# A change to a kernel

A Trainium2 kernel in raw Bass. Each change is traced through the code before it is run; then its result is given, and at the end why.

## The inputs

From the reference program:

~~~python
kernel_name = 'mk_decoder_preln_d2_seqx_r8_d2a8e2'
~~~

The reference program's inputs, by name, type and shape:

~~~text
x: float32 [16, 128, 128]
ctx_512: float32 [16, 120, 64]
L0_attn_W_in: float32 [128, 512]
L0_attn_W_delta: float32 [256, 256]
L0_attn_b_delta: float32 [256]
L0_attn_W_B: float32 [256, 16]
L0_attn_W_C: float32 [256, 16]
L0_attn_A_log: float32 [256, 16]
L0_attn_D_param: float32 [256]
L0_attn_W_out: float32 [256, 128]
L0_xattn_Wq: float32 [128, 128]
L0_xattn_bq: float32 [128]
L0_xattn_Wk: float32 [64, 128]
L0_xattn_bk: float32 [128]
L0_xattn_Wv: float32 [64, 128]
L0_xattn_bv: float32 [128]
L0_ffn_w_router: float32 [128, 8]
L0_ffn_w1: float32 [8, 128, 256]
L0_ffn_w3: float32 [8, 128, 256]
L0_ffn_w2: float32 [8, 256, 128]
L0_ffn_sw1: float32 [128, 256]
L0_ffn_sw3: float32 [128, 256]
L0_ffn_sw2: float32 [256, 128]
L1_attn_omega: float32 [1, 1, 256]
L1_attn_Win: float32 [512, 128]
L1_attn_Wl: float32 [256, 256]
L1_attn_bl: float32 [256]
L1_attn_Wv: float32 [256, 256]
L1_attn_bv: float32 [256]
L1_attn_Wout: float32 [128, 256]
L1_xattn_Wq: float32 [128, 128]
L1_xattn_bq: float32 [128]
L1_xattn_Wk: float32 [64, 128]
L1_xattn_bk: float32 [128]
L1_xattn_Wv: float32 [64, 128]
L1_xattn_bv: float32 [128]
L1_xattn_Wo: float32 [128, 128]
L1_xattn_bo: float32 [128]
L1_ffn_gate_wi: float32 [128, 512]
L1_ffn_gate_bi: float32 [512]
L1_ffn_gate_wo: float32 [512, 128]
L1_ffn_gate_bo: float32 [128]
L1_ffn_exp_wi: float32 [8, 128, 512]
L1_ffn_exp_bi: float32 [8, 512]
L1_ffn_exp_wo: float32 [8, 512, 128]
L1_ffn_exp_bo: float32 [8, 128]
~~~

## The kernel

This version passes the check below. Parts that the changes do not touch are left out, as marked.

~~~python
import numpy as np
import concourse.bass as bass
from concourse import mybir
from contextlib import ExitStack
F32 = mybir.dt.float32
BF16 = mybir.dt.bfloat16
F32R = mybir.dt.float32r
ALU = mybir.AluOpType
ACT = mybir.ActivationFunctionType
AX = mybir.AxisListType
P = 128
B, T, D = 16, 128, 128
N = B * T
GB = 4
NG = B // GB
GT = GB * T
DI = 256
HI = DI // P
NS = 16
LK, DC = 120, 64
E = 8
H0 = 256
M0 = H0 // P
# ... lines 24 to 33 left out
NC = T // C4
KG = GB * NC
SPAN = 8
NSPAN = NC // SPAN
DRIVE = 4
# ... lines 39 to 44 stand in the diff
        def sb(name, shape, dt=F32):
            return ctx.enter_context(nc.sbuf_tensor(name, shape, dt))
        def sem(name):
            return ctx.enter_context(nc.semaphore(name))
        ps = ctx.enter_context(nc.psum_tensor("ps", [P, 8, GT], F32))
        X = sb("X", [P, B, D])
# ... lines 51 to 63 left out
        negA = sb("negA", [P, HI, NS])
# ... lines 65 to 69 left out
        coef = sb("coef", [P, 4, HI])
# ... lines 71 to 74 left out
        for name, shape in (
            ("W_in", [P, 4, P]), ("W_delta", [P, HI, DI]), ("b_delta", [P, HI]), ("W_BC", [P, HI, 2 * NS]),
            ("A_log", [P, HI, NS]), ("D_param", [P, HI]), ("W_out", [P, HI, D]),
            ("Wq0", [P, P]), ("bq0", [P, 1]), ("Wk0", [DC + 1, P]), ("Wv0", [DC + 1, P]), ("ctxT", [DC + 1, B, LK]),
            ("router0", [P, E]),
            ("omega", [P, HI]), ("Win1", [P, 4, P]), ("Wl", [P, HI, DI]), ("bl", [P, HI]), ("Wv", [P, HI, DI]),
            ("bv", [P, HI]), ("Wout1", [P, HI, D]),
            ("Wq1", [P, P]), ("bq1", [P, 1]), ("Wk1", [DC + 1, P]), ("Wv1", [DC + 1, P]), ("Wo1", [P, P]),
            ("bo1", [1, P]),
            ("gate_wi", [P, M1, P]), ("gate_bi", [P, M1]), ("gate_wo", [P, M1, D]), ("gate_bo", [1, D]),
# ... lines 85 to 87 left out
        ew0 = sb("ew0", [P, 2, 3, M0 * P])
        with nc.sbuf_tensor("R", [P, 4, 2, 2 * GT], F32) as R:
            pass
        sb("over_R0", [P, 2, 2 * GT])
        xhl = sb("xhl", [P, 2, N], F32R)
        whl = sb("whl", [P, 2, 2, GT], F32R)
        with nc.sbuf_tensor("G", [P, 6, HI, N], F32) as G:
# ... lines 95 to 97 left out
        kz = sb("kz", [P, 2, 2, HQ * LK], F32R)
        ew1 = R[:, 0, :, :].rearrange("p s (w n) -> p s w n", w=2)
        S = {}
        for name in (
            "x_in0", "x_in1", "x_in2", "x_in3", "w_win", "w_mamba", "w_ctx", "w_lru", "w_att", "w_gate", "w_e0a", "w_e0b", "w_e1a", "w_e1b", "out_sent",
            "const", "const_rest", "dve_step", "act_step", "pool_step",
            "ln_stats", "ln_scale", "ln_xn_a", "ln_xn_b", "ln_tr", "ln_xnT", "ln_lo", "w_upper", "w_split",
            "in_mm", "in_silu", "dl_mm", "delta", "column0", "du", "bc_mm", "bc_split",
            "diag_ready", "b_bcast", "c_bcast", "decay", "b_copied", "drive", "scanned", "hc", "hc_pool", "c_copied", "y_acc", "y_gated", "a_out", "a_res",
            "q_mm", "q_ev", "k_mm", "k_ev", "v_mm", "v_ev", "sc_mm", "sc_max", "sc_exp", "pt_mm", "pt_ev", "pv_mm", "pv_res",
# ... lines 108 to 115 left out
            "up1_mm", "act1", "hid1", "down1", "res1", "coef_done", "coef_sp", "omega_sp",
# ... lines 117 to 121 left out
            def __call__(self, ins):
                self.n += 1
                ins.then_inc(self.s, 1)
                self.eng.wait_ge(self.s, self.n)
        block = ctx.enter_context(nc.Block())
# ... lines 127 to 132 stand in the diff
            else:
                eng.wait_ge(S["hc"], n_dve(i))
        SPLIT = (0, 2, 3, 5)
        PARTS = ((0, 0), (0, 1), (1, 0))
        ln_bank = lambda i, g: g + 4 * (i in (2, 5))
        wslot = lambda n: (n + 1) % 2
        N_E0, N_WIN1, N_GATE, N_E1 = 1, E + 2, E + 3, E + 4
        gcols = lambda g: slice(g * GT, (g + 1) * GT)
        gb = lambda g: slice(g * GB, (g + 1) * GB)
# ... lines 142 to 156 stand in the diff
        hidr = G[:, 4, :, :].rearrange("p h (s n) -> p (h s) n", n=2 * GT)
        pair = G[:, 5, 0, :].rearrange("p (k b e f) -> p k b e f", k=2, b=B, e=E)
        gl = G[:, 3, 0, :].rearrange("p (b d) -> p b d", b=B)
        top = G[:, 3, 1, 0:B * 8].rearrange("p (b k) -> p b k", b=B)
        cwT = G[0:E, 5, 1, :].rearrange("p (b t) -> p b t", b=B)
        xi, z1, lam, vv, nb, ww = (GBUF(i) for i in range(6))
# ... lines 163 to 188 left out
        def y_out(g, h):
            if h == 0:
                return r0[:, gcols(g)]
            return (R[:, 2, 0, :] if g < 2 else R[:, 3, 1, :])[:, g % 2 * GT:(g % 2 + 1) * GT]
# ... lines 193 to 199 left out
        khl = R[:, 2:4, :, :].rearrange("p i s n -> p i (s n)")[:, :, 0:B * LK].rearrange("p i (b k) -> p i b k", b=B)
        v1S = G[:, 1, 0, :].rearrange("p (b d) -> p b d", b=B)
        p1 = G[:, 2, 0, 0:NH * LK].rearrange("p (h k) -> p h k", h=NH)
        e1 = G[:, 2, 1, 0:NH * LK].rearrange("p (h k) -> p h k", h=NH)
        eT = G[:, 3, :, :].rearrange("p s (h q) -> p s h q", h=NH)
        vz = G[:, 4, 0, 0:2 * HQ * P].rearrange("p (s j c) -> p s j c", s=2, j=HQ)
        oT = G[:, 4, 1, 0:P]
        bo_b = G[:, 4, 1, P:2 * P]
        rsum = G[:, 4, 1, 2 * P:3 * P]
        omask = G[:, 4, 1, 3 * P:4 * P].rearrange("p (j m) -> p j m", j=HQ)
        def bank(i, n=1):
            return ps[:, i:i + n, :]
        by_position = lambda ap: ap.rearrange("p (b c i) -> p i c b", b=GB, i=C4)
        @block.sync
        def _(sp):
            for g in range(NG):
                sp.dma_start(X[:, gb(g), :], a["x"].rearrange("b t d -> t b d")[:, gb(g), :]).then_inc(S[f"x_in{g}"], 16)
# ... lines 217 to 226 left out
            load("w_ctx", (("ctxT", a["ctxT"]), ("Wq0", a["Wq0"]), ("bq0", a["bq0"]), ("Wk0", a["Wk0"]),
# ... lines 228 to 235 left out
            def expert0(slot, s, w1, w3, w2):
                sp.dma_start(ew0[:, slot, 0, :], w1).then_inc(S[s], 16)
                sp.dma_start(ew0[:, slot, 1, :], w3).then_inc(S[s], 16)
                sp.dma_start(ew0[:, slot, 2, :].rearrange("p (m n) -> p m n", m=M0), half(w2)).then_inc(S[s], 16)
# ... lines 240 to 255 left out
            for g in range(NG):
                sp.wait_ge(S["res1"], NG * (E - 1) + g + 1)
                sp.dma_start(out.rearrange("b t d -> t b d")[:, gb(g), :], X[:, gb(g), :]).then_inc(S["out_sent"], 16)
            sp.wait_ge(S["out_sent"], 16 * NG)
        @block.gpsimd
        def _(pool):
            step = Chain(pool, S["pool_step"])
            gp = nc.gpsimd
            def ln_scale(i, groups=range(NG)):
                for g in groups:
                    pool.wait_ge(S["ln_stats"], i * NG + g + 1)
                    step(gp.tensor_tensor(rstd[:, gb(g)], small[:, 0, gb(g)], mhalf[:, gb(g)], ALU.pow))
                    gp.tensor_tensor(shift[:, gb(g)], nmean[:, gb(g)], rstd[:, gb(g)], ALU.mult).then_inc(S["ln_scale"], 1)
# ... lines 269 to 275 left out
            ln_scale(0)
# ... lines 277 to 292 left out
            def drive(i):
                if i % NS == 0:
                    pool.wait_ge(S["du"], i // NS + 1)
                pool.wait_ge(S["b_copied"], i + 1)
                if i >= 3:
                    pool.wait_ge(S["scanned"], i - 2)
                gp.tensor_tensor(halves(dBu[i % 3]), duT[:, :, gcols(i // NS)],
                                 Bsb[:, i % 4:i % 4 + 1, :].broadcast_to([P, HI, GT]), ALU.mult).then_inc(S["drive"], 1)
            def pool_hc(i):
                k = n_pool(i) - 1
                pool.wait_ge(S["scanned"], i + 1)
# ... lines 304 to 306 left out
                gp.tensor_tensor(halves(hC[i % 3]), halves(hst[i % 3]),
                                 Csb[:, k % 2:k % 2 + 1, :].broadcast_to([P, HI, GT]), ALU.mult).then_inc(S["hc_pool"], 1)
            for i in range(3):
                drive(i)
            for i in range(NG * NS):
                if i + 3 < NG * NS:
                    drive(i + 3)
# ... lines 314 to 320 stand in the diff
                    pool.wait_ge(S["up_mm"], M0 * NG * (e - 1))
# ... lines 322 to 327 stand in the diff
            pool.wait_ge(S["w_lru"], 16 * 6)
            pool.wait_ge(S["up_mm"], M0 * NG * E)
            split(N_WIN1, w["Win1"][:].rearrange("p m n -> p (m n)"))
            ln_scale(3)
            pool.wait_ge(S["xz_ev"], 1)
            for g in range(NG):
# ... lines 334 to 336 left out
                if g == 1:
                    pool.wait_ge(S["xz_ev"], 4 * NG)
                    gp.memset(cp[:, 0:GT], 0.0)
                elif g >= 2:
                    pool.wait_ge(S["dots_mm"], 2 * g - 2)
                pool.wait_ge(S["nb_done"], g + 1)
                N = pos(nb, g)
# ... lines 344 to 360 left out
            def drive_of(q):
# ... lines 362 to 364 left out
                step(gp.tensor_tensor(d, d, sk.unsqueeze(1).broadcast_to([P, HI, C4 * NG, GB * DRIVE]), ALU.mult))
# ... lines 366 to 382 left out
            ln_scale(4)
# ... lines 384 to 388 left out
            def keys(b):
                if b >= 2:
                    pool.wait_ge(S["hs_mm"], 2 * (b - 1))
                for i in range(2):
                    ins = gp.tensor_tensor(kz[:, b % 2, i, :].rearrange("p (j k) -> p j k", j=HQ),
                                           khl[:, i, b, :].unsqueeze(1).broadcast_to([P, HQ, LK]),
                                           hmask[:].unsqueeze(2).broadcast_to([P, HQ, LK]), ALU.mult)
                ins.then_inc(S["kz_ready"], 1)
            pool.wait_ge(S["hk_lo"], NG)
            keys(0)
# ... lines 399 to 401 left out
            gp.tensor_tensor(X[:], X[:], bo_b.unsqueeze(1).broadcast_to([P, B, D]), ALU.add).then_inc(S["bo_add"], 1)
            for b in range(B):
                if b + 1 < B:
                    keys(b + 1)
                if b >= 2:
                    pool.wait_ge(S["hv_sum"], b - 1)
                for j in range(HQ):
                    ins = gp.tensor_copy(vz[0:LK, b % 2, j].rearrange("p (r i d) -> p r i d", r=4, i=HQ)[:, :, j, :],
                                         v1S[0:LK, b, :].rearrange("p (r i d) -> p r i d", r=4, i=HQ)[:, :, j, :])
                ins.then_inc(S["vz_ready"], 1)
                if b % GB == GB - 2 and b > GB:
                    ln_scale(5, (b // GB - 1,))
            pool.wait_ge(S["w_gate"], 16 * 6)
            split(N_GATE, w["gate_wi"][:].rearrange("p m n -> p (m n)"))
            def split_e1(e):
# ... lines 417 to 419 left out
                elif e == 1:
                    pool.wait_ge(S["gu_mm"], M1 * NG)
                split(N_E1 + e, ew1[:, e % 2, 0])
            ln_scale(5, (NG - 1,))
# ... lines 424 to 426 left out
        def _(act):
            sc = nc.scalar
            step = Chain(act, S["act_step"])
            def normalize(i, g):
                act.wait_ge(S["ln_scale"], i * NG + g + 1)
                for b in range(g * GB, g * GB + GB // 2):
                    ins = sc.activation(xn[:, b, :], X[:, b, :], ACT.Identity, scale=rstd[:, b:b + 1], bias=shift[:, b:b + 1])
                ins.then_inc(S["ln_xn_a"], 1)
            def copy_xnT(i, g):
                act.wait_ge(S["ln_tr"], i * NG + g + 1)
                src = bank(ln_bank(i, g))[:, 0, :]
                if i == 2:
                    sc.copy(xnT[:, gcols(g)], src)
                if i == 3:
                    sc.copy(row(xhl[:, 0], g).rearrange("p i (c b) -> p i c b", b=GB), by_position(src)).then_inc(S["ln_xnT"], 1)
                else:
                    sc.copy((xhl[:, 0] if i in SPLIT else xnT)[:, gcols(g)], src).then_inc(S["ln_xnT"], 1)
            def layer_norm(i):
                for g in range(NG + 1):
                    if g < NG:
                        normalize(i, g)
                    if g:
                        copy_xnT(i, g - 1)
            for g in range(NG):
                normalize(0, g)
                if 1 <= g < NG - 1:
                    copy_xnT(0, g - 1)
                if g == 0:
                    act.wait_ge(S["w_win"], 16)
                    sc.copy(whl[:, wslot(0), 0], w["W_in"][:].rearrange("p m n -> p (m n)")).then_inc(S["w_upper"], 1)
            act.wait_ge(S["w_mamba"], 16 * 7)
            step(sc.activation(negA[:].rearrange("p h n -> p (h n)"), w["A_log"][:].rearrange("p h n -> p (h n)"), ACT.Exp))
            sc.mul(negA[:].rearrange("p h n -> p (h n)"), negA[:].rearrange("p h n -> p (h n)"), -1.0)
            for g in range(NG):
                if g >= 1 and g + 1 < NG:
                    copy_xnT(0, g + 1)
                for m in range(4):
                    act.wait_ge(S["in_mm"], 4 * g + m + 1)
                    dst = uT if m < HI else zT
                    sc.activation(dst[:, m % HI, gcols(g)], bank(4 + m)[:, 0, :], ACT.Silu).then_inc(S["in_silu"], 1)
            def b_copy(i):
# ... lines 468 to 470 left out
                sc.copy(Bsb[:, i % 4, :], bank(4)[:, 0, :]).then_inc(S["b_copied"], 1)
            def c_copy(i):
                k = n_pool(i) - 1
                act.wait_ge(S["c_bcast"], i + 1)
# ... lines 475 to 480 stand in the diff
                    act.wait_ge(S["dl_mm"], HI * g + m + 1)
                    sc.activation(dT[:, m, gcols(g)], bank(2 * (g % 2) + m)[:, 0, :], ACT.Softplus,
                                  bias=w["b_delta"][:, m:m + 1]).then_inc(S["delta"], 1)
                    if g == NG - 1:
                        b_copy(m)
            for g in range(NG):
                act.wait_ge(S["delta"], HI * (g + 1))
                for n in range(NS):
                    i, j = g * NS + n, n % 2
                    if i >= 2:
                        act.wait_ge(S["scanned"], i - 1)
                    else:
                        act.wait_ge(S["column0"], i + 1)
                    for m in range(HI):
                        sc.activation(
                            bank(2 * j + m)[:, 0, :].rearrange("p (b t) -> p b t", b=GB)[:, :, 1:T],
                            dT[:, m, gcols(g)].rearrange("p (b t) -> p b t", b=GB)[:, :, 1:T], ACT.Exp,
                            scale=negA[:, m, n:n + 1]).then_inc(S["decay"], 1)
                    if i + 2 < NG * NS:
# ... lines 500 to 505 stand in the diff
            def keys_and_values(i, k_copy, v_copy):
                for g in range(NG):
                    normalize(i, g)
                    k_copy(g)
                    if g:
                        copy_xnT(i, g - 1)
# ... lines 512 to 534 stand in the diff
                    act.wait_ge(S["up_mm"], k + 1)
# ... lines 536 to 545 stand in the diff
                    copy_xnT(2, NG - 2 + i)
                if i == 3:
                    act.wait_ge(S["rt_sub"], 1)
                    sc.activation(router[:, 1, :, :], router[:, 0, :, :], ACT.Exp).then_inc(S["rt_exp"], 1)
            for g in range(NG):
                normalize(3, g)
                if g == NG - 2:
                    for c in range(NG - 1):
                        copy_xnT(3, c)
            act.wait_ge(S["coef_done"], 1)
            def xz_copy(g):
                for m in range(4):
                    act.wait_ge(S["xz_mm"], 4 * g + m + 1)
                    sc.copy(row((xi if m < HI else z1)[:, m % HI], g), mix(bank(4 + m)[:, 0, :])).then_inc(S["xz_ev"], 1)
            def carry_last(g):
                act.wait_ge(S["w_done"], g + 1)
                sc.copy(pos(wc, g)[:, :, 3], pos(ww, g)[:, :, 3]).then_inc(S["w3_done"], 1)
            def e_copy(g):
                act.wait_ge(S["dots_mm"], 2 * g + 2)
                sc.copy(row(cp, g)[:, 1:C4], e_psum(g).rearrange("p (i k) -> p i k", k=KG)).then_inc(S["e_ev"], 1)
            xz_copy(0)
            copy_xnT(3, NG - 1)
            xz_copy(1)
            for g in range(NG):
                for m in range(HI):
                    act.wait_ge(S["l_mm"], HI * g + m + 1)
                    sc.activation(row(lam[:, m], g), mix(bank(m)[:, 0, :]), ACT.Sigmoid, bias=w["bl"][:, m:m + 1])\
                        .then_inc(S["l_ev"], 1)
                for m in range(HI):
                    act.wait_ge(S["v2_mm"], HI * g + m + 1)
                    sc.activation(row(vv[:, m], g), mix(bank(2 - 2 * m)[:, 0, :]), ACT.Identity, bias=w["bv"][:, m:m + 1])\
# ... lines 577 to 580 left out
                sc.activation(sq[:, g % 2], pos(vv, g), ACT.Square).then_inc(S["sq_done"], 1)
                for m in range(HI):
                    act.wait_ge(S["l_ev"], HI * g + m + 1)
                    sc.activation(row(lam[:, m], g), row(lam[:, m], g), ACT.Exp, scale=coef[:, 2, m:m + 1])\
# ... lines 585 to 592 left out
            for m in range(HI):
                sc.activation(z1[:, m, :], z1[:, m, :], ACT.Silu).then_inc(S["z_silu"], 1)
            def last_local(c):
                if c >= 2:
                    act.wait_ge(S["r_h"], c - 1)
                sc.copy(ws[:, c % 2, :, :, C4 + 1].rearrange("p h (g b) -> p h g b", b=GB), ends(gl3, c)).then_inc(S["g3_in"], 1)
            def h_copy(r, q):
                act.wait_ge(S["h_read" if q == 0 else "h_done"], r + 1)
                for i in (2 * q, 2 * q + 1):
                    ins = sc.copy(parts(vv)[:, :, i, :, span_cols(r)], h_span(i))
                ins.then_inc(S["h_ev"], 1)
            for m in range(HI):
                sc.mul(w["Wout1"][:, m, :], w["Wout1"][:, m, :], -1.0).then_inc(S["z_silu"], 1)
# ... lines 606 to 608 left out
            for c in range(NC):
# ... lines 610 to 614 left out
                sc.copy(s_sb.rearrange("p (q k) -> p q k", k=KG)[:, :, GB * c:GB * c + GB],
# ... lines 616 to 628 left out
            def v1_copy(g):
                act.wait_ge(S["hv_mm"], g + 1)
                sc.copy(v1S[0:LK, gb(g), :], bank(4 + g)[0:LK, 0, :].rearrange("p (b d) -> p b d", b=GB)).then_inc(S["hv_ev"], 1)
# ... lines 632 to 634 left out
            sc.copy(bo_b, bank(0)[:, 0, 0:P]).then_inc(S["bo_ev"], 1)
            for g in range(NG):
                act.wait_ge(S["hq_mm"], g + 1)
                sc.activation(qhl[:, 0, gcols(g)], bank(4 + g)[:, 0, :], ACT.Identity, bias=w["bq1"][:, 0:1]).then_inc(S["hq_ev"], 1)
            for b in range(B):
                for q in range(2):
# ... lines 641 to 645 left out
                    sc.activation(e1[:, hh, :], p1[:, hh, :], ACT.Exp, scale=float(DK) ** -0.5).then_inc(S["hs_exp"], 1)
                    if b >= 2:
                        act.wait_ge(S["hd_mm"], b - 1)
                    for r in (2 * q, 2 * q + 1):
                        act.wait_ge(S["ht_mm"], 4 * b + r + 1)
                        sc.copy(eT[0:LK, b % 2, HQ * r:HQ * r + HQ, :].rearrange("p h q -> p (h q)"),
                                bank(4 + r % 2)[0:LK, 0, :]).then_inc(S["ht_ev"], 1)
# ... lines 653 to 678 left out
        def _(dve):
            v = nc.vector
            step = Chain(dve, S["dve_step"])
            def ln_stats(i, g):
                bs = range(g * GB, (g + 1) * GB)
                for b in bs:
                    ins = v.bn_stats(stats[:, b, :], X[:, b, :])
                step(ins)
                for b in bs:
                    ins = v.bn_aggr(mv[:, b, :], stats[:, b, :])
                step(ins)
                v.tensor_scalar(nmean[:, gb(g)], mv[:, gb(g), 0], -1.0, None, ALU.mult)
                v.tensor_scalar(small[:, 0, gb(g)], mv[:, gb(g), 1], EPS, None, ALU.add).then_inc(S["ln_stats"], 1)
            def ln_norm(i, g):
                dve.wait_ge(S["ln_scale"], i * NG + g + 1)
                for b in range(g * GB + GB // 2, (g + 1) * GB):
                    ins = v.tensor_scalar(xn[:, b, :], X[:, b, :], mv[:, b, 0:1], rstd[:, b:b + 1], ALU.subtract, ALU.mult)
                ins.then_inc(S["ln_xn_b"], 1)
            def ln_lower(i, g):
                dve.wait_ge(S["ln_xnT"], i * NG + g + 1)
                src = bank(ln_bank(i, g))[:, 0, :]
                if i == 3:
                    lo, hi = (row(xhl[:, j], g).rearrange("p i (c b) -> p i c b", b=GB) for j in (1, 0))
                    v.tensor_tensor(lo, by_position(src), hi.bitcast(F32), ALU.subtract).then_inc(S["ln_lo"], 1)
                else:
                    v.tensor_tensor(xhl[:, 1, gcols(g)], src, xhl[:, 0, gcols(g)].bitcast(F32), ALU.subtract).then_inc(S["ln_lo"], 1)
            def layer_norm(i, complete, beside=lambda g: None):
                for g in range(NG + 2):
                    if g < NG:
                        complete(g)
                        ln_stats(i, g)
                    if 1 <= g <= NG:
                        ln_norm(i, g - 1)
                    if g >= 2 and i in SPLIT:
                        ln_lower(i, g - 2)
                    if g >= 2:
                        beside(g - 2)
# ... lines 716 to 723 left out
            def weigh(val, cw):
# ... lines 725 to 728 left out
                return v.tensor_tensor(cw, router[:, 4], small[:, 1, :].unsqueeze(2).broadcast_to([P, B, E]), ALU.mult)
# ... lines 730 to 735 left out
            for g in range(NG + 2):
                if g < NG:
                    x_ready(g)
                    ln_stats(0, g)
                if 1 <= g <= NG:
                    ln_norm(0, g - 1)
                if g == 2:
                    split_W_in()
                if g >= 2:
                    ln_lower(0, g - 2)
# ... lines 746 to 749 left out
            def bc_split(g):
                dve.wait_ge(S["bc_mm"], g + 1)
                psBC = bank(4 + g)[0:2 * NS, 0, :]
                rem = yT[0:2 * NS, 0, gcols(g)]
                mid = yT[0:2 * NS, 1, gcols(g)].bitcast(BF16)[:, 0:GT]
# ... lines 755 to 773 left out
            def scan(i):
# ... lines 775 to 779 left out
                v.tensor_tensor_scan(hst[i % 3], bank(2 * j, 2).rearrange("p h n -> p (h n)"), dBu[i % 3], 0.0,
                                     ALU.mult, ALU.add).then_inc(S["scanned"], 1)
            def gate_y(g):
                dve.wait_ge(S["y_acc"], (g + 1) * NS)
                v.tensor_tensor(yT[:, :, gcols(g)], bank(6, 2), zT[:, :, gcols(g)], ALU.mult).then_inc(S["y_gated"], 1)
            scan(0)
            for i in range(NG * NS):
                g, n = divmod(i, NS)
                if i + 1 < NG * NS:
                    scan(i + 1)
                if not on_pool(i):
                    dve.wait_ge(S["scanned"], i + 1)
                    dve.wait_ge(S["c_bcast"], i + 1)
                    if i >= 3:
# ... lines 794 to 803 stand in the diff
                    v.tensor_tensor(X[:, gb(g), :], X[:, gb(g), :], bank(g)[:, 0, :].rearrange("p (b d) -> p b d", b=GB),
# ... lines 805 to 820 stand in the diff
                dve.wait_ge(S["pv_mm"], g + 1)
                for b in range(GB):
                    bi = g * GB + b
# ... lines 824 to 837 stand in the diff
                step(v.tensor_reduce(small[:, 1, :], lg, AX.X, ALU.max))
                v.tensor_tensor(router[:, 0], lg, small[:, 1, :].unsqueeze(2).broadcast_to([P, B, E]), ALU.subtract)\
                    .then_inc(S["rt_sub"], 1)
                v.memset(pair[:, 0].rearrange("p b e f -> p b (e f)")[:, :, 0:E * E:E + 1], 0.0)
            def add_expert(i, cw, e, dn, rs):
                g = i % NG
                dve.wait_ge(S[dn], i + 1)
                for b in range(GB):
                    bi = g * GB + b
                    ins = v.scalar_tensor_tensor(X[:, bi, :], bank(4 + i % 2)[:, 0, b * D:(b + 1) * D], cw[:, bi, e:e + 1],
                                                 X[:, bi, :], ALU.mult, ALU.add)
                ins.then_inc(S[rs], 1)
            def hidden(i):
                if i >= 2:
                    dve.wait_ge(S["down0"], i - 1)
                for m in range(M0):
                    dve.wait_ge(S["silu0"], M0 * i + m + 1)
                    v.tensor_tensor(hidr[:, i % 2, m * GT:(m + 1) * GT], sh[:, i % 2, m * GT:(m + 1) * GT],
# ... lines 856 to 861 left out
            for i in range((E + 1) * NG + 1):
# ... lines 863 to 870 left out
                if i < 2:
                    ln_lower(2, NG - 2 + i)
                elif i == NG - 1:
                    subtract_top_logit()
                elif i == NG:
                    dve.wait_ge(S["rt_exp"], 1)
                    compare(probs, range(E // 2))
                elif i == NG + 1:
                    compare(probs, range(E // 2, E))
                    step(v.tensor_reduce(router[:, 2], pair[:, 0], AX.X, ALU.add))
                if i > E * NG:
                    g = i - 1 - E * NG
                    dve.wait_ge(S["res0"], i)
                    ln_stats(3, g)
                    if g:
                        ln_norm(3, g - 1)
            ln_norm(3, NG - 1)
            for g in range(NG):
                ln_lower(3, g)
# ... lines 890 to 1010 left out
            def k_lower(g):
                dve.wait_ge(S["hk_ev"], g + 1)
                v.tensor_tensor(khl[:, 1, gb(g), :].bitcast(F32R), bank(4 + g)[:, 0, 0:GB * LK].rearrange("p (b k) -> p b k", b=GB),
                                khl[:, 0, gb(g), :], ALU.subtract).then_inc(S["hk_lo"], 1)
# ... lines 1015 to 1019 left out
            def subtract_max(b, q):
# ... lines 1021 to 1027 left out
                v.tensor_tensor(p1[:, hh, :].rearrange("p (g j) k -> p g j k", j=HQ), sc2,
                                top8.unsqueeze(3).broadcast_to([P, 2, HQ, LK]), ALU.subtract).then_inc(S["hs_sub"], 1)
# ... lines 1030 to 1082 left out
            for e in range(1, E):
                ins = v.tensor_tensor(pair[:, 0, :, e, 0:e], le[:, :, 0:e], le[:, :, e:e + 1].broadcast_to([P, B, e]), ALU.is_equal)
            step(ins)
            step(v.tensor_reduce(router[:, 2], pair[:, 0], AX.X, ALU.add))
            for k in range(2):
                step(v.tensor_tensor(router[:, 3], top[:, :, k:k + 1].broadcast_to([P, B, E]), le, ALU.is_gt))
# ... lines 1089 to 1094 left out
            v.tensor_tensor(cw1[:], router[:, 4], small[:, 1, :].unsqueeze(2).broadcast_to([P, B, E]), ALU.mult).then_inc(S["gl_cw"], 1)
            dve.wait_ge(S["gl_cw"], 1)
            for i in range(E * NG + 1):
# ... lines 1098 to 1105 left out
                if 0 <= g < NG and turn == 0:
                    dve.wait_ge(S["wt_mm"], g + 1)
                    v.tensor_copy(cwT[:, gb(g), :], bank(6)[0:E, 0, :].rearrange("p (b t) -> p b t", b=GB)).then_inc(S["wt_ev"], 1)
                elif 0 <= g < NG:
                    dve.wait_ge(S["eb_mm"], g + 1)
                    dve.wait_ge(S["res1"], i)
                    v.tensor_tensor(X[:, gb(g), :], X[:, gb(g), :], bank(7)[:, 0, :].rearrange("p (b d) -> p b d", b=GB),
# ... lines 1113 to 1115 left out
        def _(pe):
            mm = nc.tensor.matmul
            def transpose_xn(i, g):
                for b in range(GB):
                    if b % (GB // 2) == 0:
                        pe.wait_ge(S["ln_xn_b" if b else "ln_xn_a"], i * NG + g + 1)
                    ins = nc.tensor.transpose(bank(ln_bank(i, g))[:, 0, b * T:(b + 1) * T], xn[:, g * GB + b, :], ident[:])
                ins.then_inc(S["ln_tr"], 1)
            def down(i, ks, lhs, rhs, o, width=D):
                for b in range(GB):
                    for k in range(ks):
                        ins = mm(bank(o)[:, 0, b * width:(b + 1) * width], lhs(k, b), rhs(k), start=k == 0, stop=k == ks - 1)
                return ins
            def up(out, n, m, g):
                for k, (i, j) in enumerate(PARTS):
                    rhs = row(xhl[:, j], g) if n == N_WIN1 else xhl[:, j, gcols(g)]
                    ins = mm(mix(out) if n == N_WIN1 else out, whl[:, wslot(n), i, m * P:(m + 1) * P], rhs, start=k == 0, stop=k == 2)
# ... lines 1133 to 1144 left out
            for g in range(NG):
                pe.wait_ge(S["in_silu"], 4 * (NG - 1) + g + 1)
                pe.wait_ge(S["in_silu"], 4 * g + HI)
                for k in range(HI):
                    ins = mm(bank(4 + g)[0:2 * NS, 0, :], w["W_BC"][:, k, :], uT[:, k, gcols(g)], start=k == 0, stop=k == HI - 1)
                ins.then_inc(S["bc_mm"], 1)
            def broadcast(bank_i, r, g, s):
                mm(bank(bank_i)[:, 0, :], sel[:, r, :], bc3[:, gcols(g)],
                   start=True, stop=True).then_inc(S[s], 1)
            def b_row(i):
# ... lines 1155 to 1166 stand in the diff
                    ins = mm(bank(6 + m)[:, 0, :], ident[:], hC[i % 3][:, m * GT:(m + 1) * GT], start=False,
                             stop=i % NS == NS - 1, skip_group_check=True)
                ins.then_inc(S["y_acc"], 1)
            for g in range(NG):
                for m in range(HI):
                    if g >= 2:
                        pe.wait_ge(S["delta"], HI * (g - 2) + m + 1)
                    for k in range(HI):
                        ins = mm(bank(2 * (g % 2) + m)[:, 0, :], w["W_delta"][:, k, m * P:(m + 1) * P], uT[:, k, gcols(g)],
                                 start=k == 0, stop=k == HI - 1)
                    ins.then_inc(S["dl_mm"], 1)
                if g == NG - 2:
                    pe.wait_ge(S["const_rest"], 1)
                    pe.wait_ge(S["bc_split"], NG)
# ... lines 1181 to 1189 stand in the diff
                    if g:
                        pe.wait_ge(S["y_gated"], g)
                    else:
                        pe.wait_ge(S["diag_ready"], HI)
                    for m in range(HI):
# ... lines 1195 to 1238 stand in the diff
                pe.wait_ge(S["ln_lo"], 2 * NG - 1)
# ... lines 1240 to 1246 stand in the diff
                    if g == 0:
                        pe.wait_ge(S["w_split"], N_E0 + e + 1)
                    if e == 0:
                        pe.wait_ge(S["ln_lo"], NG + g + 1)
# ... lines 1251 to 1259 stand in the diff
                if i == 2:
                    router_logits()
                if i >= 1:
                    c = i - 1
                    pe.wait_ge(S["hid0"], M0 * (c + 1))
# ... lines 1265 to 1267 left out
                    down(c, M0, lambda k, b: hidr[:, c % 2, k * GT + b * T:k * GT + (b + 1) * T],
                         lambda k: ew0[:, sl, 2, k * D:(k + 1) * D], 4 + c % 2).then_inc(S["down0"], 1)
# ... lines 1270 to 1281 left out
            def lam_or_v(g, wt, banks, done, freed):
                for m in range(HI):
                    if freed[m][1] > 0:
                        pe.wait_ge(S[freed[m][0]], freed[m][1])
                    for k in range(HI):
                        ins = mm(mix(bank(banks[m])[:, 0, :]), wt[:, k, m * P:(m + 1) * P], row(xi[:, k], g),
                                 start=k == 0, stop=k == HI - 1)
                    ins.then_inc(S[done], 1)
            def v_dot_v(g):
# ... lines 1291 to 1293 left out
                for i in range(C4):
                    for k in range(HI):
                        ins = mm(bank(3)[:, 0, i:i + 1], sq[:, g % 2, k, i], ones[:, 0:1], start=k == 0, stop=k == HI - 1)
                ins.then_inc(S["vt_mm"], 1)
            def spread_reciprocal(g):
                pe.wait_ge(S["rvv_done"], g + 1)
                for i in range(C4):
                    ins = mm(bank(3)[:, 0, i * KG:(i + 1) * KG], rvv[:, g, i:i + 1].broadcast_to([P, P]), ident[:], start=True, stop=True)
                ins.then_inc(S["vv_mm"], 1)
            def chunk_dots(g):
# ... lines 1304 to 1306 left out
                elif g:
# ... lines 1308 to 1312 left out
                for b, (first, n) in enumerate(((0, 3), (3, 2), (5, 1))):
                    pe.wait_ge(S["k_in"], 3 * g + b + 1)
                    for k in range(HI):
                        ins = mm(bank(dot_bank(g) + b)[:, 0, 0:n * KG], ones[:], kp[g % 2][:, k, first:first + n, :], start=k == 0, stop=k == HI - 1)
                ins.then_inc(S["dots_mm"], 1)
                pe.wait_ge(S["e_in"], g + 1)
                for k in range(HI):
                    ins = mm(e_psum(g), ones[:], ep[g % 2][:, k], start=k == 0, stop=k == HI - 1)
# ... lines 1321 to 1347 left out
            for c in range(NC):
                pe.wait_ge(S["r_sum"], c + 1)
                mm(slot(c), ones[:], us[:, c % 2], start=False, stop=True, skip_group_check=True).then_inc(S["s_mm"], 1)
# ... lines 1351 to 1370 left out
            for g in range(NG):
                pe.wait_ge(S["hv_ev"], g + 1)
                pe.wait_ge(S["ln_xnT"], 4 * NG + g + 1)
                mm(bank(4 + g)[:, 0, :], w["Wq1"][:], xnT[:, gcols(g)], start=True, stop=True).then_inc(S["hq_mm"], 1)
                if g == 0:
                    mm(bank(0)[:, 0, 0:P], ones[0:1, :], w["bo1"][:], start=True, stop=True).then_inc(S["bo_mm"], 1)
# ... lines 1377 to 1411 left out
            def head_out(b):
                pe.wait_ge(S["ho_ev"], b + 1)
                mm(bank(6 + b % 2)[:, 0, 2 * P:3 * P], oT, w["Wo1"][:], start=True, stop=True).then_inc(S["hw_mm"], 1)
# ... lines 1415 to 1460 left out
            for i in range(E * NG + 1):
# ... lines 1462 to 1471 left out
                if i >= 1:
# ... lines 1473 to 1479 left out
                    down(c, M1, lambda k, b: G[:, 2, c % 2, k * GT + b * T:k * GT + (b + 1) * T],
                         lambda k: ew1[:, sl, 1, k * D:(k + 1) * D], 4 + c % 2).then_inc(S["down1"], 1)
# ... lines 1482 to 1533 left out
~~~

## The check

Each version is built for the chip and then run in the instruction-level simulator with its race detector on. The run must end, and the outputs must be finite and agree with the reference within bounds. A version can fail by a data race, a semaphore race, a deadlock, NaN or inf, wrong values, a read of memory that it has not written, or a refusal by the build. The simulator fills memory that was never written with NaN and refuses most reads of bytes that still belong to an earlier tile. The race detector takes semaphore waits and drains, with what follows from them, as order. Queue order serves between TensorE's matmuls and transposes, except in the row-tile case below; on another engine it does not order a compute instruction's write after an earlier compute instruction's read, whatever the distance. It also counts as data races, when nothing orders them, two engines on one PSUM bank and 32-partition quadrant, reads included; two matmuls from different row tiles of one tiling mode into one bank and quadrant; and two Pool instructions in which different Q7 cores both read or both write the same 16 partitions, the cores being counted from each operand's start partition. A wait on an engine's compute instruction covers its earlier compute instructions. Most reads of SBUF or PSUM bytes last written under another tensor's name are refused, padding included.

## Change 1, to the kernel above

~~~diff
--- before.py
+++ after.py
@@ -39,6 +39,7 @@
 NDRIVE = NC // DRIVE
 FIRST_ROUND = (10, 18, 26)
 POOL_HC = (1, 4, 7, 10, 13)
+KV_FIRST = 20
 EB = 8
 def decoder_program(nc, a, out):
     with ExitStack() as ctx:
@@ -127,6 +128,9 @@
         on_pool = lambda i: i % NS in POOL_HC
         n_pool = lambda i: sum(on_pool(k) for k in range(i + 1))
         n_dve = lambda i: i + 1 - n_pool(i)
+        makes_kv = lambda i: KV_FIRST <= i < KV_FIRST + 4 * NG and i % 2 == 0
+        kv_of = lambda i: (i - KV_FIRST) // 2
+        c_bank = lambda i: 4 if i == NG * NS - 1 else 5
         def wait_hc(eng, i):
             if on_pool(i):
                 eng.wait_ge(S["hc_pool"], n_pool(i))
@@ -142,15 +146,14 @@
         GBUF = lambda i: G[:, i, :, :]
         uT, zT, dT, duT = (GBUF(i) for i in range(4))
         yT = GBUF(4)
-        tmpT = GBUF(5)
         dBu = [R[:, 0, 0, :], R[:, 0, 1, :], LN[:, 0, 0:2 * GT]]
         hst = [R[:, 1, 0, :], R[:, 1, 1, :], LN[:, 0, 2 * GT:4 * GT]]
         hC = [R[:, 2, 0, :], R[:, 2, 1, :], LN[:, 1, 0:2 * GT]]
         Csb = LN[:, 1, 2 * GT:4 * GT].rearrange("p (i n) -> p i n", n=GT)
         Bsb = R[:, 3, :, :].rearrange("p s (i n) -> p (s i) n", n=GT)
         qT = G[:, 0, 0, :]
-        kT = G[:, 0, 1, 0:B * LK].rearrange("p (b k) -> p b k", b=B)
-        vS = G[:, 1, 0, :].rearrange("p (b d) -> p b d", b=B)
+        kT = G[:, 5, 0, 0:B * LK].rearrange("p (b k) -> p b k", b=B)
+        vS = G[:, 5, 1, :].rearrange("p (b d) -> p b d", b=B)
         pr = G[:, 1, 1, 0:B * LK].rearrange("p (b k) -> p b k", b=B)
         prT = G[:, 2, 0, :].rearrange("p (b q) -> p b q", b=B)
         sh = G[:, 3, :, :].rearrange("p h (s n) -> p (h s) n", n=2 * GT)
@@ -314,7 +317,6 @@
                 if on_pool(i):
                     pool_hc(i)
             step(gp.memset(nones[:], -1.0))
-            ln_scale(1)
             def split_e0(e):
                 pool.wait_ge(S["w_e0b" if e % 2 else "w_e0a"], 48 * (e // 2 + 1))
                 if e >= 2:
@@ -322,6 +324,7 @@
                 split(N_E0 + e, ew0[:, e % 2, 0:2].rearrange("p w n -> p (w n)"))
             split_e0(0)
             split_e0(1)
+            ln_scale(1)
             ln_scale(2)
             for e in range(2, E + 1):
                 split_e0(e)
@@ -475,6 +478,12 @@
                 if k >= 2:
                     act.wait_ge(S["hc_pool"], k - 1)
                 sc.copy(Csb[:, k % 2, :], bank(5)[:, 0, :]).then_inc(S["c_copied"], 1)
+            def k0_copy(g):
+                act.wait_ge(S["k_mm"], g + 1)
+                sc.copy(kT[:, gb(g), :], bank(4)[:, 0, 0:GB * LK].rearrange("p (b k) -> p b k", b=GB)).then_inc(S["k_ev"], 1)
+            def v0_copy(g):
+                act.wait_ge(S["v_mm"], g + 1)
+                sc.copy(vS[0:LK, gb(g), :], bank(4)[0:LK, 0, :].rearrange("p (b d) -> p b d", b=GB)).then_inc(S["v_ev"], 1)
             sc.activation(coef[:, 1, :], w["omega"][:], ACT.Softplus).then_inc(S["omega_sp"], 1)
             for g in range(NG):
                 for m in range(HI):
@@ -500,6 +509,10 @@
                         b_copy(i + 2)
                     if i >= 2 and on_pool(i - 2):
                         c_copy(i - 2)
+                    if makes_kv(i) and kv_of(i) < NG:
+                        k0_copy(kv_of(i))
+                    elif makes_kv(i):
+                        v0_copy(kv_of(i) - NG)
             for i in range(NG * NS - 2, NG * NS):
                 if on_pool(i):
                     c_copy(i)
@@ -512,23 +525,44 @@
                         v_copy(g - 1)
                 copy_xnT(i, NG - 1)
                 v_copy(NG - 1)
-            def k0_copy(g):
-                act.wait_ge(S["k_mm"], g + 1)
-                sc.copy(kT[:, gb(g), :], bank(4 + g)[:, 0, 0:GB * LK].rearrange("p (b k) -> p b k", b=GB)).then_inc(S["k_ev"], 1)
-            def v0_copy(g):
-                act.wait_ge(S["v_mm"], g + 1)
-                sc.copy(vS[0:LK, gb(g), :], bank(4 + g)[0:LK, 0, :].rearrange("p (b d) -> p b d", b=GB)).then_inc(S["v_ev"], 1)
-            act.wait_ge(S["y_gated"], NG)
-            keys_and_values(1, k0_copy, v0_copy)
-            for g in range(NG):
+            def queries(g):
                 act.wait_ge(S["q_mm"], g + 1)
                 sc.activation(qT[:, gcols(g)], bank(4 + g)[:, 0, :], ACT.Identity, bias=w["bq0"][:, 0:1]).then_inc(S["q_ev"], 1)
-            for g in range(NG):
+            def exponentials(g):
                 act.wait_ge(S["sc_max"], g + 1)
                 for b in range(GB):
                     sc.activation(pr[:, g * GB + b, :], bank(g)[:, 0, b * LK:(b + 1) * LK], ACT.Exp,
                                   bias=small[:, 1, g * GB + b:g * GB + b + 1],
                                   accum_out=small[:, 2, g * GB + b:g * GB + b + 1]).then_inc(S["sc_exp"], 1)
+            def probabilities(g):
+                act.wait_ge(S["pt_mm"], g + 1)
+                sc.copy(prT[0:LK, gb(g), :], bank(4 + g)[0:LK, 0, :].rearrange("p (b q) -> p b q", b=GB)).then_inc(S["pt_ev"], 1)
+            normalize(1, 0)
+            copy_xnT(1, 0)
+            queries(0)
+            normalize(1, 1)
+            copy_xnT(1, 1)
+            queries(1)
+            exponentials(0)
+            normalize(1, 2)
+            probabilities(0)
+            copy_xnT(1, 2)
+            queries(2)
+            normalize(1, 3)
+            copy_xnT(1, 3)
+            exponentials(1)
+            queries(3)
+            probabilities(1)
+            exponentials(2)
+            normalize(2, 0)
+            probabilities(2)
+            exponentials(3)
+            copy_xnT(2, 0)
+            normalize(2, 1)
+            probabilities(3)
+            copy_xnT(2, 1)
+            normalize(2, 2)
+            normalize(2, 3)
             def silu_up(i):
                 for m in range(M0):
                     k = M0 * i + m
@@ -536,10 +570,6 @@
                     if i >= 2:
                         act.wait_ge(S["hid0"], k + 1 - 2 * M0)
                     sc.activation(sh[:, i % 2, m * GT:(m + 1) * GT], bank(m)[:, 0, :], ACT.Silu).then_inc(S["silu0"], 1)
-            for g in range(NG):
-                normalize(2, g)
-                if 1 <= g < NG - 1:
-                    copy_xnT(2, g - 1)
             for i in range((E + 1) * NG):
                 silu_up(i)
                 if i < 2:
@@ -794,10 +824,9 @@
                         dve.wait_ge(S["y_acc"], i - 2)
                     v.tensor_tensor(hC[i % 3].rearrange("p (h n) -> p h n", h=HI),
                                     hst[i % 3].rearrange("p (h n) -> p h n", h=HI),
-                                    bank(5).broadcast_to([P, HI, GT]), ALU.mult).then_inc(S["hc"], 1)
+                                    bank(c_bank(i)).broadcast_to([P, HI, GT]), ALU.mult).then_inc(S["hc"], 1)
                 if n == 1 and g:
                     gate_y(g - 1)
-            gate_y(NG - 1)
             def add_out(done, res):
                 def complete(g):
                     dve.wait_ge(S[done], g + 1)
@@ -805,16 +834,14 @@
                                     ALU.add).then_inc(S[res], 1)
                     dve.wait_ge(S[res], g + 1)
                 return complete
-            layer_norm(1, add_out("a_out", "a_res"))
-            dve.wait_ge(S["omega_sp"], 1)
-            v.tensor_scalar(coef[:, 2, :], coef[:, 1, :], -8.0, None, ALU.mult).then_inc(S["coef_done"], 1)
-            for g in range(NG):
+            def score_max(g):
                 dve.wait_ge(S["sc_mm"], g + 1)
                 v.tensor_reduce(small[:, 1, gb(g)], bank(g)[:, 0, 0:GB * LK].rearrange("p (b k) -> p b k", b=GB), AX.X,
                                 ALU.max, negate=True).then_inc(S["sc_max"], 1)
-            for g in range(NG):
-                dve.wait_ge(S["pt_mm"], g + 1)
-                v.tensor_copy(prT[0:LK, gb(g), :], bank(4 + g)[0:LK, 0, :].rearrange("p (b q) -> p b q", b=GB)).then_inc(S["pt_ev"], 1)
+            add_gated_y = add_out("a_out", "a_res")
+            def first_half(g):
+                add_gated_y(g)
+                ln_stats(1, g)
             def add_attended(g):
                 dve.wait_ge(S["sc_exp"], GB * (g + 1))
                 step(v.reciprocal(small[:, 3, gb(g)], small[:, 2, gb(g)]))
@@ -824,14 +851,34 @@
                     v.scalar_tensor_tensor(X[:, bi, :], bank(g)[:, 0, b * D:(b + 1) * D], small[:, 3, bi:bi + 1], X[:, bi, :],
                                            ALU.mult, ALU.add).then_inc(S["pv_res"], 1)
                 dve.wait_ge(S["pv_res"], GB * (g + 1))
-            for g in range(NG):
+            def second_half(g):
                 add_attended(g)
                 ln_stats(2, g)
-                if g >= 1:
-                    ln_norm(2, g - 1)
-                if g >= 2:
-                    ln_lower(2, g - 2)
-            ln_norm(2, NG - 1)
+            first_half(0)
+            gate_y(NG - 1)
+            ln_norm(1, 0)
+            first_half(1)
+            first_half(2)
+            ln_norm(1, 1)
+            score_max(0)
+            first_half(3)
+            ln_norm(1, 2)
+            ln_norm(1, 3)
+            score_max(1)
+            second_half(0)
+            score_max(2)
+            second_half(1)
+            score_max(3)
+            ln_norm(2, 0)
+            second_half(2)
+            ln_norm(2, 1)
+            ln_lower(2, 0)
+            second_half(3)
+            ln_norm(2, 2)
+            ln_lower(2, 1)
+            ln_norm(2, 3)
+            dve.wait_ge(S["omega_sp"], 1)
+            v.tensor_scalar(coef[:, 2, :], coef[:, 1, :], -8.0, None, ALU.mult).then_inc(S["coef_done"], 1)
             def subtract_top_logit():
                 dve.wait_ge(S["rt_mm"], 1)
                 lg = bank(6)[:, 0, 0:B * E].rearrange("p (b e) -> p b e", b=B)
@@ -1155,12 +1202,23 @@
                 if i:
                     pe.wait_ge(S["b_copied"], i)
                 broadcast(4, i % NS, i // NS, "b_bcast")
+            def keys(g, copied):
+                pe.wait_ge(S["b_copied"], copied)
+                mm(bank(4)[:, 0, 0:GB * LK], w["Wk0"][:], w["ctxT"][:, gb(g), :].rearrange("p b k -> p (b k)"),
+                   start=True, stop=True).then_inc(S["k_mm"], 1)
+            def values(g, copied):
+                pe.wait_ge(S["b_copied"], copied)
+                for b in range(GB):
+                    ins = mm(bank(4)[0:LK, 0, b * D:(b + 1) * D], w["ctxT"][:, g * GB + b, :], w["Wv0"][:], start=True, stop=True)
+                ins.then_inc(S["v_mm"], 1)
             def c_row(i):
-                if i and on_pool(i - 1):
+                if i == NG * NS - 1:
+                    pe.wait_ge(S["b_copied"], NG * NS)
+                elif i and on_pool(i - 1):
                     pe.wait_ge(S["c_copied"], n_pool(i - 1))
                 elif i:
                     pe.wait_ge(S["hc"], n_dve(i - 1))
-                broadcast(5, i % NS + NS, i // NS, "c_bcast")
+                broadcast(c_bank(i), i % NS + NS, i // NS, "c_bcast")
             def y_sum(i):
                 wait_hc(pe, i)
                 for m in range(HI):
@@ -1181,9 +1239,14 @@
                     b_row(0)
             b_row(1)
             b_row(2)
+            pe.wait_ge(S["w_ctx"], 16 * 6)
             for i in range(NG * NS):
                 g, n = divmod(i, NS)
-                if i + 3 < NG * NS:
+                if makes_kv(i) and kv_of(i) < NG:
+                    keys(kv_of(i), i + 3)
+                elif makes_kv(i):
+                    values(kv_of(i) - NG, i + 3)
+                elif i + 3 < NG * NS:
                     b_row(i + 3)
                 c_row(i)
                 if n == 2:
@@ -1195,44 +1258,64 @@
                         mm(bank(6 + m)[:, 0, :], diagD[:, m, :], uT[:, m, gcols(g)], start=True, stop=False, skip_group_check=True)
                 if i >= 2:
                     y_sum(i - 2)
-            y_sum(NG * NS - 2)
-            y_sum(NG * NS - 1)
-            for g in range(NG):
-                pe.wait_ge(S["y_gated"], NG)
+                if makes_kv(i):
+                    if kv_of(i) < NG:
+                        pe.wait_ge(S["k_ev"], kv_of(i) + 1)
+                    else:
+                        pe.wait_ge(S["v_ev"], kv_of(i) - NG + 1)
+                    b_row(i + 3)
+            def out_projection(g):
+                pe.wait_ge(S["y_gated"], g + 1)
+                if g < 2:
+                    pe.wait_ge(S["scanned"], NG * NS - 1)
                 down(g, HI, lambda k, b: yT[:, k, (g * GB + b) * T:(g * GB + b + 1) * T], lambda k: w["W_out"][:, k, :], g)\
                     .then_inc(S["a_out"], 1)
-            pe.wait_ge(S["w_ctx"], 16 * 6)
-            for g in range(NG):
-                mm(bank(4 + g)[:, 0, 0:GB * LK], w["Wk0"][:], w["ctxT"][:, gb(g), :].rearrange("p b k -> p (b k)"),
-                   start=True, stop=True).then_inc(S["k_mm"], 1)
-            for g in range(NG):
-                transpose_xn(1, g)
-                pe.wait_ge(S["k_ev"], g + 1)
-                for b in range(GB):
-                    ins = mm(bank(4 + g)[0:LK, 0, b * D:(b + 1) * D], w["ctxT"][:, g * GB + b, :], w["Wv0"][:], start=True, stop=True)
-                ins.then_inc(S["v_mm"], 1)
-            for g in range(NG):
-                pe.wait_ge(S["v_ev"], g + 1)
+            def queries(g):
                 pe.wait_ge(S["ln_xnT"], NG + g + 1)
                 mm(bank(4 + g)[:, 0, :], w["Wq0"][:], xnT[:, gcols(g)], start=True, stop=True).then_inc(S["q_mm"], 1)
-            for g in range(NG):
+            def scores(g):
                 pe.wait_ge(S["q_ev"], g + 1)
                 for b in range(GB):
                     bi = g * GB + b
                     ins = mm(bank(g)[:, 0, b * LK:(b + 1) * LK], qT[:, bi * T:(bi + 1) * T], kT[:, bi, :], start=True, stop=True)
                 ins.then_inc(S["sc_mm"], 1)
-            for g in range(NG):
+            def probabilities(g):
                 pe.wait_ge(S["sc_exp"], GB * (g + 1))
-                pe.wait_ge(S["v_ev"], g + 1)
                 for b in range(GB):
                     ins = nc.tensor.transpose(bank(4 + g)[0:LK, 0, b * T:(b + 1) * T], pr[:, g * GB + b, :], ident[:])
                 ins.then_inc(S["pt_mm"], 1)
-            for g in range(NG):
+            def attend(g):
                 pe.wait_ge(S["pt_ev"], g + 1)
                 for b in range(GB):
                     ins = mm(bank(g)[:, 0, b * D:(b + 1) * D], prT[0:LK, g * GB + b, :], vS[0:LK, g * GB + b, :], start=True, stop=True)
                 ins.then_inc(S["pv_mm"], 1)
+            out_projection(0)
+            y_sum(NG * NS - 2)
+            y_sum(NG * NS - 1)
+            out_projection(1)
+            transpose_xn(1, 0)
+            out_projection(2)
+            queries(0)
+            out_projection(3)
+            scores(0)
+            transpose_xn(1, 1)
+            queries(1)
+            scores(1)
+            probabilities(0)
+            transpose_xn(1, 2)
+            queries(2)
+            attend(0)
+            scores(2)
+            transpose_xn(1, 3)
+            queries(3)
+            scores(3)
+            probabilities(1)
+            attend(1)
+            probabilities(2)
+            attend(2)
             transpose_xn(2, 0)
+            probabilities(3)
+            attend(3)
             transpose_xn(2, 1)
             def router_logits():
                 pe.wait_ge(S["ln_xnT"], 3 * NG)
@@ -1240,7 +1323,6 @@
                 for b in range(B):
                     ins = mm(bank(6)[:, 0, b * E:(b + 1) * E], xnT[:, b * T:(b + 1) * T], w["router0"][:], start=True, stop=True)
                 ins.then_inc(S["rt_mm"], 1)
-            pe.wait_ge(S["pv_res"], B)
             for i in range((E + 1) * NG + 1):
                 e, g = divmod(i, NG)
                 if i < (E + 1) * NG:
@@ -1251,9 +1333,13 @@
                     for m in range(M0):
                         if i:
                             pe.wait_ge(S["silu0"], M0 * (i - 1) + m + 1)
+                        else:
+                            pe.wait_ge(S["pv_res"], GB * (m + 1))
                         up(bank(m)[:, 0, :], N_E0 + e, m, g)
                         if i:
                             pe.wait_ge(S["hid0"], M0 * (i - 1) + m + 1)
+                        else:
+                            pe.wait_ge(S["pv_res"], GB * (M0 + m + 1))
                         up(bank(2 + m)[:, 0, :], N_E0 + e, M0 + m, g).then_inc(S["up_mm"], 1)
                 if i < 2:
                     transpose_xn(2, NG - 2 + i)
~~~

### Trace

1. Hunks in order.
- Constants: `KV_FIRST = 20`.
- Helpers: `makes_kv`, `kv_of`, `c_bank` (bank 4 for i=63, else 5).
- Buffers: `tmpT` is dropped; `kT` moves from G[:,0,1] to G[:,5,0] and `vS` from G[:,1,0] to G[:,5,1].
- Pool: `ln_scale(1)` moves after `split_e0(0)` and `split_e0(1)`.
- ACT: `k0_copy`/`v0_copy` now read bank 4 and run inside the scan loop, after `b_copy(i + 2)` and `c_copy(i - 2)`. The attention stage is interleaved, and the `prT` copy moves to ACT.
- DVE: `hc` reads `bank(c_bank(i))`, the last `gate_y` moves after `first_half(0)`, and the stages are interleaved.
- PE: `keys`/`values` use bank 4 in the scan loop, and `b_row(i + 3)` is postponed on those trips. `c_row` has a new last case. Output projection, attention and the first up-projection waits are reordered.

2. Index range. `makes_kv` holds for i = 20, 22, ..., 34 (limit 20+16=36), so `kv_of` = 0..7: four keys, then four values. On ACT, `k0_copy(0..3)` and `v0_copy(0..3)` match the PE side one for one. The counts of k_mm, k_ev, v_mm and v_ev all end at 4.

3. First trip, i=20. PE runs `keys(0, 23)`, waiting b_copied >= 23, which is `b_copy(22)` on ACT trip 20. The earlier broadcast in bank 4 is therefore read out. `c_row(20)` follows: 19 % 16 = 3 is not in POOL_HC, so it waits hc at n_dve(19). DVE's product for 19 first needs `scan(20)`, whose decays ACT issues in trip 20 before any copy. PE then does `y_sum(18)`, waits k_ev >= 1, and issues `b_row(23)`. ACT trip 20 runs the decays, `b_copy(22)`, no c_copy (18 % 16 = 2), then `k0_copy(0)`, for which k_mm is already on its way. Trip 20 gets through, and bank 4 is handed over through b_copied and k_ev.

4. Trips 21 and 22. PE trip 21 issues `b_row(24)` first, then `c_row(21)`. Since 20 % 16 = 4 is in POOL_HC, that waits c_copied >= n_pool(20) = 7. ACT produces it by `c_copy(20)` in trip 22, after `b_copy(24)`, whose broadcast is already issued. `k0_copy(1)` comes after `c_copy(20)` in that trip, so it does not obstruct. PE trip 22 runs `keys(1, 25)`, then `c_row(22)` waiting on hc for 21 (21 % 16 = 5), which is a DVE product. The new order again advances, and `b_row(25)` follows k_ev >= 2.

5. Can a trip combine the postponed `b_row` with a `c_row` that waits on ACT? That needs even i with i-1 in POOL_HC modulo 16: i-1 = 23 (7), 29 (13), 33 (1). The first is i=24.
- PE trip 24 issues `keys(2, 27)`: b_copied >= 27 comes from `b_copy(26)` in ACT trip 24, and `b_row(26)` was issued in PE trip 23. It passes.
- PE then meets `c_row(24)`: `elif i and on_pool(i - 1): pe.wait_ge(S["c_copied"], n_pool(i - 1))`. Pool indices up to 23 are 1, 4, 7, 10, 13, 17, 20, 23, so it needs c_copied >= 8.
- The eighth increment is `c_copy(23)`, issued by ACT only in trip 25, by `if i >= 2 and on_pool(i - 2): c_copy(i - 2)`.
- ACT trip 25 has `b_copy(i + 2)` = `b_copy(27)` ahead of it.

6. What does `b_copy(27)` need? It copies bank 4 into Bsb[:, 3] and increments b_copied. Its wait lines are left out. The printed increment is `broadcast(4, ..., "b_bcast")`, and the printed parallel in `c_copy` is `act.wait_ge(S["c_bcast"], i + 1)`. A copy of broadcast 27 has to follow 28 increments of b_bcast. Otherwise it would copy keys or an older row and race with PE.

The 28th b_bcast comes from `b_row(27)`. On a kv trip the first branch replaces it, and it is issued at the end of PE trip 24, after `c_row(24)`, `y_sum(22)` and the k_ev wait.

The cycle is: PE `c_row(24)` waits for `c_copy(23)`; that sits behind ACT `b_copy(27)`; that waits for `b_row(27)`; that sits behind PE `c_row(24)`. Both engines are stopped in instruction order. The Trainium skill gives ScalarE a strict FIFO queue and lets TensorE pull only LDWEIGHTS ahead, matmuls staying in program order, so nothing overtakes.

7. Can another producer break it? c_copied is incremented only in `c_copy`, in ascending order; the tail loop's calls come after trip 63. b_bcast through `b_row` has no other call for 27. Before the change, PE trip 24 issued `b_row(27)` ahead of `c_row(24)`, so ACT trip 25 could pass. The reordering alone closes the cycle, and it depends on no timing.

8. Does an earlier trip fail otherwise? Trips 20 to 22 were followed above. Trip 23 issues `b_row(26)` first, then `c_row(23)` waiting on hc for 22 (22 % 16 = 6), which is DVE. The new destinations in G[:,5] lie outside uT, zT, dT, duT and yT (G 0..4). `kT` takes 16*120 = 1920 of 2048 columns. Whether left-out lines still use G[:,5] cannot be told. The ctx operands are covered by `pe.wait_ge(S["w_ctx"], 16 * 6)` before the loop; the number of its loads is partly left out.

9. Later places, briefly. For i=63, `c_row` uses bank 4 after b_copied >= 64, and DVE reads bank 4 through `c_bank`. `out_projection(0)` and `(1)` write banks 0 and 1 after scanned >= 63, that is scan(62), which used banks 0 and 1. scan(63) uses banks 2 and 3. Projections 2 and 3 have y_gated >= 3 and 4, and y_gated 4 follows scan(63) through y_acc. On DVE, `first_half(0)` precedes `gate_y(3)` and needs only a_out 1, which PE issues before the last `y_sum`s. `pair` overwrites kT only after rt_mm, which is behind all scores on PE. For i=0 the up matmuls wait pv_res 4, 8, 12 and 16 for banks 0 to 3. None of these is reached.

10. Weighing. The cycle at PE trip 24 / ACT trip 25 occurs on every schedule and precedes everything in step 9. Its one unseen link, the b_bcast wait in `b_copy`, is required by the data it copies. The forecast is that the run stops with TensorE at `c_row(24)` and ScalarE at `b_copy(27)`.

Verdict before the run: it deadlocks (chance of passing: 4 in 100).

### Result

The version deadlocked.

~~~text
DeadlockException: Deadlock detected!
simulate(): machine quiescent with 15 timeline(s) still parked — deadlock:
  Core 0: PE waits for ACT, ACT waits for PE.
  Core 0: PE is stuck at I-6093 (Matmult, kernel.py:1199): c_copied (Sem146) is 7 and must be >= 8. ACT I-1234 (TensorCopy, kernel.py:480) would add 1, but comes 3 instructions after I-1230, where ACT is stuck; 12 more instructions would add to it.
  Core 0: ACT is stuck at I-1230 (EventSemaphore, just before kernel.py:474): b_bcast (Sem138) is 27 and must be >= 28. PE I-6099 (Matmult, kernel.py:1199) would add 1, but comes 4 instructions after I-6093, where PE is stuck; 36 more instructions would add to it.
  Core 0: SP is stuck at I-95 (DMACopy, kernel.py:240): down0 (Sem171) is 0 and must be >= 4. PE I-6603 (Matmult, kernel.py:1174) would add 1, but comes 339 instructions after I-6093, where PE is stuck; 35 more instructions would add to it.
  Core 0: PL is stuck at I-323 (EventSemaphore, just before kernel.py:310): c_copied (Sem146) is 7 and must be >= 8. ACT I-1234 (TensorCopy, kernel.py:480) would add 1, but comes 3 instructions after I-1230, where ACT is stuck; 12 more instructions would add to it.
  Core 0: DVE is stuck at I-3222 (EventSemaphore, just before kernel.py:825): c_bcast (Sem139) is 24 and must be >= 25. PE I-6093 (Matmult, kernel.py:1199) would add 1, but PE is stuck at it; 39 more 
~~~

## Trying a fix

Steps 5 and 6 found this cycle. TensorE is held at `c_row(24)` with c_copied 7 of 8; ScalarE is held before `b_copy(27)` with b_bcast 27 of 28, three instructions short of `c_copy(23)`. A repair must issue `b_row(27)` before `c_row(24)`. The last message line is cut.

~~~diff
--- before.py
+++ after.py
@@ -1245,7 +1245,9 @@
                 if makes_kv(i) and kv_of(i) < NG:
                     keys(kv_of(i), i + 3)
+                    pe.wait_ge(S["k_ev"], kv_of(i) + 1)
                 elif makes_kv(i):
                     values(kv_of(i) - NG, i + 3)
-                elif i + 3 < NG * NS:
+                    pe.wait_ge(S["v_ev"], kv_of(i) - NG + 1)
+                if i + 3 < NG * NS:
                     b_row(i + 3)
                 c_row(i)
@@ -1259,10 +1261,4 @@
                 if i >= 2:
                     y_sum(i - 2)
-                if makes_kv(i):
-                    if kv_of(i) < NG:
-                        pe.wait_ge(S["k_ev"], kv_of(i) + 1)
-                    else:
-                        pe.wait_ge(S["v_ev"], kv_of(i) - NG + 1)
-                    b_row(i + 3)
             def out_projection(g):
                 pe.wait_ge(S["y_gated"], g + 1)
~~~

`b_row(i + 3)` again precedes `c_row(i)` on every trip, also at i = 30 and 34, which follow the pool indices 29 and 33. The copy that k_ev or v_ev awaits sits in ACT trip i behind `b_copy(i + 2)` and `c_copy(i - 2)`, whose broadcasts TensorE issued in earlier trips. Bank 4 keeps its handover and the counts stay. The risk is a race in the reordered attention stage or a left-out use of G[:,5], which the deadlock hid. Chance of passing: 86 in 100.

The patched version passed the check.

The run confirms that the cycle is gone and that neither the risked race nor a conflicting left-out use of `G[:,5]` shows in the simulator; the patched version was not run on a chip. It cures the fault. On eight trips `c_row(i)` and `y_sum(i - 2)` now come after the copy, though the cycle could close on only three of them (i = 24, 30 and 34). "must issue" is too strong: `c_copy(i - 2)` before `b_copy(i + 2)` also opens the cycle (untested). "on every trip" is false: `if i + 3 < NG * NS:` skips the last three.

## Why change 1 failed

Each engine meets its waits in instruction order, which the code and the message show. The Trainium skill's pages on PSUM and TensorE make ScalarE strict FIFO and keep matmuls in program order, only LDWEIGHTS being pulled ahead, so a chip would hang too (not run). Before the change each trip that had a `b_row(i + 3)` issued it ahead of its `c_row(i)`.

The trace in hindsight. The forecast was right, and by the real cause; steps 5 and 6 decided it. Step 6 inferred the left-out b_bcast wait in `b_copy`, and the message confirms it. Step 9 is thin on `out_projection(2)`: y_gated >= 3 alone does not follow scan(63), but `y_sum(NG * NS - 1)`, earlier on PE, waits for the product of trip 63. The doubts of step 8 about other users of G[:,5] and the w_ctx count are settled for the simulator, since the patched version keeps both and passes.

To carry over. When a producer's instruction is moved later past a wait in the same queue, list for each affected trip which engine must satisfy that wait, and check whether that engine first needs the postponed instruction, directly or through another engine. Test every trip's residue, since here the first two postponed trips pass and the third closes the cycle.
